# A change to a kernel

A Trainium2 kernel in raw Bass for eight cores. Each change is traced through the code before it is run; then its result is given, and at the end why.

## The inputs

From the reference program:

~~~python
kernel_name = 'mk_seq_postln_d1_jaxref_2048_0b6d9c'
~~~

The reference program's inputs, by name, type and shape, before any split over the cores:

~~~text
L0_attn_x: float32 [4, 2048, 2048]
L0_attn_w_q: float32 [2048, 2048]
L0_attn_w_k: float32 [2048, 2048]
L0_attn_w_v: float32 [2048, 2048]
L0_attn_w_o: float32 [2048, 2048]
L0_attn_gate: float32 [1]
L0_attn_memories: float32 [4, 2048, 2048]
L0_attn_memory_norms: float32 [4, 2048]
L0_ffn_w_up: float32 [4096, 2048]
L0_ffn_w_down: float32 [2048, 4096]
~~~

## The kernel

This version passes the check below. Parts that the changes do not touch are left out, as marked.

~~~python
import math
import numpy as np
import ml_dtypes
from contextlib import ExitStack
import concourse.bass as bass
import concourse.mybir as mybir
from concourse.bass_utils import run_bass_kernel_spmd
F32 = mybir.dt.float32
BF16 = mybir.dt.bfloat16
F8 = mybir.dt.float8e4
ALU = mybir.AluOpType
AX = mybir.AxisListType
AF = mybir.ActivationFunctionType
BF = ml_dtypes.bfloat16
D = 2048
S = 2048
M4 = 4
DI = 4096
NCK = 16
NCI = 32
OWN = 1024
CH = 512
ATT_SCALE = float(128) ** -0.5
# ... lines 24 to 26 left out
Q_EPS = 1e-5
NB8 = 8
QUNITS = ([(oc, 0) for oc in range(4)] + [(oc, 1) for oc in range(4)]
          + [(oc, lc) for oc in range(4, NCK) for lc in (0, 1)]
          + [(oc, lc) for oc in range(NCK) for lc in (2, 3)])
# ... lines 32 to 40 stand in the diff
        return [("m", 0, ss) for ss in FIRST_MEM.get(step, [])]
# ... lines 42 to 56 stand in the diff
    xB = dt("xB", [4 * 128, NCK * CH], F32, kind="ExternalInput")
    x_own = dt("x_own", [OWN, D], F32, kind="ExternalInput")
# ... lines 59 to 64 left out
    wupB = dt("wupB", [8 * 128, NCK * CH], F32, kind="ExternalInput")
    wdnB = dt("wdnB", [4 * 128, NCI * CH], F32, kind="ExternalInput")
# ... lines 67 to 73 left out
    wup8 = dt("wup8", [8 * 128, NCK * CH], F8, kind="Internal")
    wdn8 = dt("wdn8", [4 * 128, NCI * CH], F8, kind="Internal")
    x2d = dt("x2d", [OWN, D], F32, kind="Internal")
    sigd = dt("sigd", [NCK * 128, OWN], BF16, kind="Internal")
    root = ExitStack()
    with root:
        def sem(name):
            return root.enter_context(nc.semaphore(name))
        base = (int(nc.sbuf_base) + 31) // 32 * 32
        def tile(name, parts, cols, dtype, at):
            return nc.alloc_sbuf_tensor_at(name, [parts, cols], dtype, offset=base + at)
        idb = tile("idb", 128, 128, BF16, 212544)
        onerf = tile("onerf", 1, 128, F32, 212000)
        onecf = tile("onecf", 128, 1, F32, 211968)
        gb = tile("gb", 128, 2, F32, 211680)
# ... lines 89 to 91 left out
        swpart = tile("swpart", 128, 128, F32, 210816)
        swr = tile("swr", 1, 8, F32, 210464)
        mntf = tile("mntf", 128, NCK * M4, F32, 210176)
        mntb = tile("mntb", 128, NCK * M4, BF16, 210048)
        xTb = tile("xTb", 128, NCK * S, BF16, 0)
        wq = [tile("wq%d" % i, 128, NCK * 128, BF16, (131072 if i < 8 else 32768) + 4096 * i) for i in range(NCK)]
        qT = tile("qT", 128, NCK * OWN, BF16, 98304)
# ... lines 99 to 101 left out
        sig = [tile("sig%d" % i, 128, CH, BF16, 184320 + 1024 * i) for i in range(3)]
        maskb = tile("maskb", 128, 256, BF16, 187392)
        nmax = tile("nmax", 128, 4, F32, 187904)
        den = tile("den", 128, 4, F32, 187936)
        rden = tile("rden", 128, 4, F32, 187968)
# ... lines 107 to 109 left out
        swst = [tile("swst%d" % i, 128, 1024, F32, 188416 + 4096 * i) for i in range(4)]
        rawT = tile("rawT", 4, OWN, F32, 204800)
        kw = tile("kw", 128, NCK * 256, BF16, 131072)
# ... lines 113 to 129 stand in the diff
        xq = tile("xq", 128, D, BF16, 204800)
        xqT = tile("xqT", 128, 8 * D, BF16, 65536)
        wup = [tile("wup%d" % j, 128, NCK * CH, F8, 131072 + 8192 * j if j < 6 else 98304 + 8192 * (j - 6))
               for j in range(8)]
        wdn = [tile("wdn%d" % u, 128, NCI * CH, F8, at) for u, at in enumerate((65536, 81920, 114688, 98304))]
# ... lines 135 to 137 left out
        rq = [tile("rq0", 128, 1024, BF16, 204800), tile("rq1", 128, 1024, BF16, 206848)]
        rqT = [tile("rqT%d" % ss, 128, DI, BF16, 8192 * ss) for ss in range(8)]
# ... lines 140 to 146 stand in the diff
        pm = tile("pm", 128, 16, F32, 209376)
        c8 = [tile("c8_%d" % i, 128, 8, F32, 209440 + 32 * i) for i in range(17)]
        (ve1, sd1, rs1, nb1, mx1, qs1, f1, rm2, hm2, ih2, s2c, hh2, f2, ve2, sd2, rs2, nb2) = c8
        ps_all = root.enter_context(nc.psum_tensor("ps_all", [128, 4096], F32))
        ps = [ps_all[:, i * 512:(i + 1) * 512] for i in range(8)]
        psb_all = ps_all.bitcast(BF16)
        psb = [psb_all[:, i * 1024:(i + 1) * 1024] for i in range(8)]
        v_own, s_own = sem("v_own"), sem("s_own")
        owned = {"v": 0, "s": 0}
        def vset(ins):
            owned["v"] += 1
            ins.then_inc(v_own, 1)
            nc.vector.wait_ge(v_own, owned["v"])
# ... lines 160 to 166 left out
        wq_in = [sem("wq_in%d" % i) for i in range(NCK)]
        k_in, v_in, sig_in = sem("k_in"), sem("v_in"), sem("sig_in")
        sw_in = [sem("sw_in%d" % i) for i in range(4)]
        mem_in = [sem("mem_in%d" % i) for i in range(4)]
# ... lines 171 to 185 stand in the diff
        wo_in = [sem("wo_in%d" % i) for i in range(4)]
        wu_in = [sem("wu_in%d" % i) for i in range(8)]
        wd_in = [sem("wd_in%d" % i) for i in range(4)]
        x2_in = [sem("x2_in%d" % i) for i in range(4)]
        xr_in, x2_st = [sem("xr_in0"), sem("xr_in1")], [sem("x2_st0"), sem("x2_st1")]
        out_st = [sem("out_st%d" % i) for i in range(4)]
        cell_mm, cell_ev = sem("cell_mm"), sem("cell_ev")
        l1a_v, l1_s, l1b_v, x2_s, l1c_v, mag_s, xq_v = (
            sem(n) for n in ("l1a_v", "l1_s", "l1b_v", "x2_s", "l1c_v", "mag_s", "xq_v"))
        xt_in, rt_in = sem("xt_in"), [sem("rt_in0"), sem("rt_in1")]
        s2_v, sq_s, rq_v = (sem(n) for n in ("s2_v", "sq_s", "rq_v"))
        l2a_v, l2_s, l2b_v, ob_s = (sem(n) for n in ("l2a_v", "l2_s", "l2b_v", "ob_s"))
        WO, UP, DN = 0, 32, 96
# ... lines 199 to 236 stand in the diff
                    g.dma_start(xTb[:, lc * 8192 + dq * 2048: lc * 8192 + (dq + 1) * 2048],
                                xB.ap()[lc * 128:(lc + 1) * 128, dq * 2048:(dq + 1) * 2048]
                                ).then_inc(x_in[lc] if lc else x0_in[dq], 16)
# ... lines 240 to 266 left out
                                ).then_inc(mem_in[mem_slot(k)], 16)
            def sigma(dcs):
# ... lines 269 to 278 stand in the diff
            sigma(range(8, 12))
            g.wait_ge(ac_mm, CELL["o", 55, 0] + 1)
            sigma(range(12, 16))
            g.wait_ge(ac_mm, CELL["v", 7, 15] + 1)
# ... lines 283 to 289 left out
            for ht in range(4):
                g.wait_ge(m_mm, (8 * 12, 8 * 13, 8 * 14, 8 * 14)[ht])
                if ht == 3:
                    g.wait_ge(m_ev, 24)
                for dq in range(4):
# ... lines 295 to 307 stand in the diff
                g.wait_ge(x2_s, b + 1)
                g.dma_start(x2d.ap()[b * 128:(b + 1) * 128, :], yb[b % 2][:]).then_inc(x2_st[b % 2], 16)
            for b in range(6):
# ... lines 311 to 313 left out
                g.dma_start(yb[b % 2][:], x_own.ap()[(b + 2) * 128:(b + 3) * 128, :]).then_inc(xr_in[b % 2], 16)
            keep(6)
            g.wait_ge(cell_mm, UP)
# ... lines 317 to 331 stand in the diff
                if ss >= 4:
                    g.wait_ge(out_st[ss % 4], 16)
                g.dma_start(yd[ss % 4][:], x2d.ap()[ss * 128:(ss + 1) * 128, :]).then_inc(x2_in[ss % 4], 16)
        def sync_program(sy):
            for dst, given in ((idb, identb), (onerf, onesrf), (onecf, onescf), (id4, ident4),
# ... lines 337 to 385 stand in the diff
            for i in range(4):
                sy.wait_ge(out_st[i], 32)
        def tensor_program(t):
            def raw(n):
# ... lines 390 to 397 stand in the diff
                    t.wait_ge(q_ev, n - 3)
                if lc:
                    t.wait_ge(x_in[lc], 64)
                for dc in range(NCK):
                    if n == 0 and dc % 4 == 0:
                        t.wait_ge(x0_in[dc // 4], 16)
                    mm = t.matmul(ps[n % 4][:, 0:CH], wq[oc][:, dc * 128:(dc + 1) * 128],
# ... lines 405 to 417 stand in the diff
                dst = free_cell(("k", p, n))
                for dc in range(NCK):
                    mm = t.matmul(dst[:, 0:CH], kw[:, dc * 256 + hip * 128: dc * 256 + hip * 128 + 128],
# ... lines 421 to 423 left out
            def values(p, kb):
                t.wait_ge(v_in, 16 * (p + 1))
                dst = free_cell(("v", p, kb))
                c0 = (kb // 4) * 8192 + (kb % 4) * 128
                for dc in range(NCK):
                    mm = t.matmul(dst[:, 0:256], xTb[:, c0 + dc * CH: c0 + dc * CH + 128],
                                  vw[:, dc * 256:(dc + 1) * 256], start=(dc == 0), stop=(dc == NCK - 1))
                mm.then_inc(ac_mm, 1)
# ... lines 432 to 438 stand in the diff
                    for oc in range(NCK):
                        mm = t.matmul(ps[0][0:1, 0:M4], sbarF[:, oc:oc + 1], mntf[:, oc * M4:(oc + 1) * M4],
                                      start=(oc == 0), stop=(oc == NCK - 1))
                    mm.then_inc(rel_mm, 1)
# ... lines 443 to 452 left out
            def retrieve(k, ss, dst):
                for dc in range(NCK):
                    mm = t.matmul(dst[:, 0:CH], sigT[:, dc * OWN + ss * 128: dc * OWN + (ss + 1) * 128],
                                  memt[mem_slot(k)][:, dc * CH:(dc + 1) * CH],
                                  start=(dc == 0), stop=(dc == NCK - 1))
                return mm
            def scored(step):
                p, h, j = step // 16, step // 8, step % 8
# ... lines 461 to 507 stand in the diff
                    if kind == "k":
# ... lines 509 to 511 left out
                    else:
# ... lines 513 to 531 stand in the diff
                t.wait_ge(m_ev, 32 * (oc // 4 + 1) - 8)
                if oc >= 2:
                    t.wait_ge(t_ev, oc - 1)
                for ss in range(8):
                    c0 = ss * CH + (oc % 4) * 128
# ... lines 537 to 568 left out
            for ss in range(8):
                for ht in range(4):
# ... lines 571 to 573 left out
                    if ss == 0:
                        t.wait_ge(m_ev, 120)
# ... lines 576 to 581 stand in the diff
                    c = UP + 8 * ss + j
                    dst = cell_bank(c)
# ... lines 584 to 603 left out
        def scalar_program(s):
            s.wait_ge(const_in, 112)
            s.activation(rr[0:1, 15:16], gb[0:1, 0:1], AF.Sigmoid).then_inc(g_sig, 1)
            for n in range(NQ):
                s.wait_ge(q_mm, n + 1)
                if n >= 2:
                    s.wait_ge(q_ev, n - 1)
                s.activation(qneg[n % 2][:], ps[n % 4][:, 0:CH], AF.Relu, scale=-1.0).then_inc(q_relu, 1)
                s.wait_ge(q_relu, n + 1)
                s.activation(qexp[n % 2][:], qneg[n % 2][:], AF.Exp, scale=-1.0).then_inc(q_exp, 1)
# ... lines 614 to 620 stand in the diff
                elif kind == "m":
                    s.wait_ge(ac_mm, i + 1)
                    s.activation(acc[0][:, n * CH:(n + 1) * CH], bank[:, 0:CH], AF.Copy,
                                 scale=coefb[:, n * M4:n * M4 + 1]).then_inc(ac_ev, 1)
                    return
                elif kind == "v":
                    dst, given = vv[p % 2][:, n * 256:(n + 1) * 256], bank[:, 0:256]
                elif kind == "o":
# ... lines 629 to 647 stand in the diff
            for n in range(8):
                taken(("k", 0, n))
# ... lines 650 to 661 stand in the diff
                    taken(cells.pop(0))
# ... lines 663 to 676 stand in the diff
                s.activation(sd1[:, b:b + 1], ve1[:, b:b + 1], AF.Sqrt).then_inc(l1_s, 1)
# ... lines 678 to 697 left out
        def vector_program(v):
# ... lines 699 to 725 stand in the diff
            vset(v.tensor_reduce(sbarF[:], sbar[:].rearrange("p (c l) -> p c l", l=4), AX.X, ALU.add))
# ... lines 727 to 732 left out
            vset(v.reduce_max(rr[0:1, 4:5], rr[0:1, 0:M4], AX.X))
            v.tensor_single_scalar(rr[0:1, 5:9], rr[0:1, 0:M4], rr[0:1, 4:5], ALU.subtract).then_inc(rel_v, 1)
            v.wait_ge(rel_exp, 1)
# ... lines 736 to 741 stand in the diff
            vset(v.tensor_single_scalar(coefb[:], ps[3][:, 0:8 * M4], ATT_EPS, ALU.max))
            vset(v.reciprocal(coefb[:], coefb[:]))
# ... lines 744 to 750 left out
            def divided(step):
                c = step % 4
# ... lines 753 to 801 stand in the diff
                cols = slice(oc * OWN, (oc + 1) * OWN)
                v.wait_ge(t_mm, oc + 1)
                v.scalar_tensor_tensor(lsT[:, cols], psb[6 + oc % 2][:, 0:1024], gb[:, 0:1], lsT[:, cols],
                                       ALU.mult, ALU.add).then_inc(t_ev, 1)
            v.wait_ge(ac_ev, len(CELL))
            for i in range(120):
# ... lines 808 to 818 left out
                else:
                    if et:
                        v.wait_ge(t_mm, 4 * et)
                    v.scalar_tensor_tensor(mtok[:, ss * CH:(ss + 1) * CH], ps[i % 6][:, 0:CH], coef, sums,
                                           ALU.mult, ALU.add).then_inc(m_ev, 1)
                if k >= 4 and m == 0 and ss >= 2 and ss % 2 == 0:
# ... lines 825 to 833 stand in the diff
                c = WO + 4 * ss + ht
                y = yb[ss % 2][:, ht * CH:(ht + 1) * CH]
                if ht == 0:
# ... lines 837 to 871 left out
            for ss in range(8):
                for ht in range(4):
# ... lines 874 to 879 stand in the diff
                if j == 0 and ss >= 1:
                    v.wait_ge(sq_s, 4 * ss - 4)
                    v.wait_ge(x2_st[0], 64)
# ... lines 883 to 904 left out
            for ss in range(8):
                for j in range(8):
                    up_cell(ss, j)
                    if ss == 0 and j < 4:
# ... lines 909 to 914 stand in the diff
                y = yd[ss % 4][:, u * CH:(u + 1) * CH]
# ... lines 916 to 950 left out
    other = np.full((128, 128), -1e9 if h == 0 else 0.0)
    return np.concatenate([tri, other], axis=1).astype(BF)
# ... lines 953 to 963 left out
def _blocked(w, width):
    rows, cols = w.shape
    b = w.reshape(rows // 128, 128, cols // width, width).transpose(2, 1, 0, 3)
    return np.ascontiguousarray(b.reshape(cols // width * 128, rows // 128 * width))
def kernel(**inputs):
# ... lines 969 to 971 left out
    shared = {
        "wqB": _blocked(f32("L0_attn_w_q").T, 128),
        "wkB": _blocked(f32("L0_attn_w_k").T, 256),
        "wvB": _blocked(f32("L0_attn_w_v").T, 256),
        "woB": _blocked(f32("L0_attn_w_o").T, CH),
        "wupB": _blocked(f32("L0_ffn_w_up").T, CH),
# ... lines 978 to 986 left out
    for core in range(8):
        h = core % 2
# ... lines 989 to 995 stand in the diff
    outp = np.empty((4, S, D), np.float32)
    for core in range(8):
        outp[core // 2, own_rows(core % 2)] = np.asarray(res.results[core]["out"])
    return outp
~~~

## The check

Each version is built for the chip and then run in the instruction-level simulator with its race detector on. The run must end, and the outputs must be finite and agree with the reference within bounds. A version can fail by a data race, a semaphore race, a deadlock, NaN or inf, wrong values, a read of memory that it has not written, or a refusal by the build. The simulator fills memory that was never written with NaN and refuses most reads of bytes that still belong to an earlier tile. The race detector takes semaphore waits and drains, with what follows from them, as order. Queue order serves between TensorE's matmuls and transposes, except in the row-tile case below; on another engine it does not order a compute instruction's write after an earlier compute instruction's read, whatever the distance. It also counts as data races, when nothing orders them, two engines on one PSUM bank and 32-partition quadrant, reads included; two matmuls from different row tiles of one tiling mode into one bank and quadrant; and two Pool instructions in which different Q7 cores both read or both write the same 16 partitions, the cores being counted from each operand's start partition. A wait on an engine's compute instruction covers its earlier compute instructions. Most reads of SBUF or PSUM bytes last written under another tensor's name are refused, padding included.

## Change 1, to the kernel above

~~~diff
--- before.py
+++ after.py
@@ -32,9 +32,12 @@
 NQ = len(QUNITS)
 NPAIR = 8
 NSTEP = 16 * NPAIR
-MAG_Q, MAG_KV = 48, 14
-SUM_STEP, THR_STEP, PIECE_STEP, LAST_PAIR = 45, 47, 50, 112
-FIRST_MEM = {123: [0], 124: [1], 125: [2], 126: [3], 127: [4], 128: [5], 129: [6, 7]}
+MAG_Q, MAG_KV = 57, 5
+SUM_STEP, THR_STEP, PIECE_STEP = 5, 7, 10
+S_BANKS = ((0, 1), (1, 1), (2, 2), (4, 2), (0, 3), (3, 3), (0, 4), (2, 4))
+LAG = 4
+LAST_PAIR = 112
+FIRST_MEM = {123: [0], 124: [1], 125: [2], 126: [3], 127: [4], 128: [5], 129: [6], 130: [7]}
 def beside(step):
     p, t = divmod(step, 16)
     if step >= NSTEP or (t >= 8 and p == NPAIR - 1):
@@ -42,15 +45,23 @@
     return [("v", p, t), ("v", p, 8 + t)] if t < 8 else [("k", p + 1, t - 8)]
 def cell_order():
     cells = [("k", 0, n) for n in range(8)]
-    for step in range(NSTEP + 2):
+    for step in range(NSTEP + LAG):
         cells += beside(step)
-        if step % 2 and step >= 3:
-            cells.append(("o", (step - 3) // 2, 0))
+        if step % 2 and step > LAG:
+            cells.append(("o", (step - LAG - 1) // 2, 0))
         if step in (SUM_STEP, THR_STEP):
             cells.append(("w", step, 0))
     return {c: i for i, c in enumerate(cells)}
 CELL = cell_order()
-NA, NP = 30, 64
+NA, NM, NP = 48, 64, 128
+def pieces_a(step):
+    return max(0, min(NA, (step - PIECE_STEP + 1) * NA // 98))
+def pieces_m(i):
+    return NA + max(0, min(NM - NA, (i - 2) // 3))
+def mags_m(i):
+    return 64 + max(0, min(64, (i - 5) * 64 // 104))
+def pieces_u(c):
+    return NM + max(0, min(NP - NM, (c - 1) * 64 // 59))
 def build_program():
     nc = bass.Bass("TRN2", target_bir_lowering=False)
     dt = nc.dram_tensor
@@ -113,17 +124,21 @@
         vw = tile("vw", 128, NCK * 256, BF16, 139264)
         kT = [tile("kT0", 128, 2 * S, BF16, 147456), tile("kT1", 128, 2 * S, BF16, 65536)]
         vv = [tile("vv0", 128, 16 * 256, BF16, 155648), tile("vv1", 128, 16 * 256, BF16, 73728)]
-        pt = [tile("pt0", 128, 16 * 256, BF16, 81920), tile("pt1", 128, 16 * 256, BF16, 90112)]
-        pp = [tile("pp%d" % i, 128, S, BF16, 163840 + 4096 * i) for i in range(3)]
+        pt = [tile("pt%d" % i, 128, 16 * 256, BF16, at) for i, at in enumerate((81920, 90112, 176128))]
+        pp = [tile("pp%d" % i, 128, S, BF16, at) for i, at in enumerate((163840, 167936, 172032, 204800))]
         sigT = tile("sigT", 128, NCK * OWN, BF16, 131072)
         ring = (0, 16384, 32768, 188416)
         memt = [tile("mem%d" % i, 128, NCK * CH, BF16, at) for i, at in enumerate(ring)]
         acc = [tile("acc0", 128, 8 * CH, F32, 49152), tile("acc1", 128, 8 * CH, F32, 81920)]
         mtok = tile("mtok", 128, 8 * CH, BF16, 65536)
-        wstA = [tile("wstA0", 128, 2048, F32, 188416), tile("wstA1", 128, 2048, F32, 196608)]
-        wstM = [tile("wstM0", 128, 2048, F32, 163840), tile("wstM1", 128, 2048, F32, 73728)]
-        tnb = tile("tnb", 128, 2048, BF16, 176128)
-        tout = [tile("tout0", 128, 2048, F8, 180224), tile("tout1", 128, 2048, F8, 182272)]
+        staging = []
+        for at in (188416, 163840, 114688):
+            late = 8192 if at == 163840 else 12288
+            staging.append(([tile("wst0_%d" % at, 128, 1024, F32, at), tile("wst1_%d" % at, 128, 1024, F32, at + 4096)],
+                            tile("tnb_%d" % at, 128, 1024, BF16, at + late),
+                            [tile("tout0_%d" % at, 128, 1024, F8, at + late + 2048),
+                             tile("tout1_%d" % at, 128, 1024, F8, at + late + 3072)]))
+        swdn = [tile("swdn%d" % i, 128, 1024, F32, at) for i, at in enumerate((73728, 77824, 176128, 180224))]
         wos = [tile("wos%d" % i, 128, NCK * CH, BF16, 16384 * i) for i in range(4)]
         yb = [tile("yb0", 128, D, F32, 180224), tile("yb1", 128, D, F32, 188416)]
         mag = tile("mag", 128, D, F32, 196608)
@@ -140,7 +155,7 @@
         yd = [tile("yd%d" % i, 128, D, F32, 131072 + 8192 * i) for i in range(4)]
         magc = tile("magc", 128, 1, F32, 208896)
         sw4 = tile("sw4", 128, 4, F32, 208928)
-        swupb, swdnb, thrup, thrdn = (sw4[:, i:i + 1] for i in range(4))
+        swupb, thrup, swdnb, thrdn = (sw4[:, i:i + 1] for i in range(4))
         st1 = tile("st1", 128, 48, F32, 209056)
         mv1 = tile("mv1", 128, 16, F32, 209248)
         mv2 = tile("mv2", 128, 16, F32, 209312)
@@ -171,15 +186,15 @@
         q_mm, q_cp, q_ev, q_relu, q_exp, raw_mm, raw_v = (
             sem(n) for n in ("q_mm", "q_cp", "q_ev", "q_relu", "q_exp", "raw_mm", "raw_v"))
         sig_st = [sem("sig_st%d" % i) for i in range(3)]
-        s_mm, mx_v, p_s, n_v, tb_mm, pt_ev = (
-            sem(n) for n in ("s_mm", "mx_v", "p_s", "n_v", "tb_mm", "pt_ev"))
+        s_mm, mx_v, p_s, n_v = (sem(n) for n in ("s_mm", "mx_v", "p_s", "n_v"))
+        pt_in = [sem("pt_in%d" % i) for i in range(4)]
         ac_mm, ac_ev = sem("ac_mm"), sem("ac_ev")
         g_sig, g_mm, g_v, sw_red = (sem(n) for n in ("g_sig", "g_mm", "g_v", "sw_red"))
         sg_all = sem("sg_all")
         rel_mm, rel_v, rel_exp, wt_v, wt_mm = (sem(n) for n in ("rel_mm", "rel_v", "rel_exp", "wt_v", "wt_mm"))
         rawt_mm, coef_v = sem("rawt_mm"), sem("coef_v")
         m_mm, m_ev = sem("m_mm"), sem("m_ev")
-        swred_v, swsc_v = sem("swred_v"), sem("swsc_v")
+        swred_v, swsc_v, sw_mm = sem("swred_v"), sem("swsc_v"), sem("sw_mm")
         t_mm, t_ev = sem("t_mm"), sem("t_ev")
         wt_in, wt_st = [sem("wt_in0"), sem("wt_in1")], [sem("wt_st0"), sem("wt_st1")]
         th_v = sem("th_v")
@@ -199,38 +214,29 @@
         def bank_of(c):
             return 2 + c % 6
         def piece(i):
-            if i < 32:
-                j, c = divmod(i, 4)
-                return wup8, wupB, j, c * 2048
-            u, c = divmod(i - 32, 8)
-            return wdn8, wdnB, u, c * 2048
-        def pieces_m(i):
-            return NA + max(0, min(NP - NA, (NP - NA) * (i - 4) // 96))
+            if i < 64:
+                j, c = divmod(i, 8)
+                return wup8, wupB, j, c * 1024
+            u, c = divmod(i - 64, 16)
+            return wdn8, wdnB, u, c * 1024
+        def stage_of(i):
+            return staging[0 if i < NA else 1 if i < NM else 2]
         def mem_slot(k):
             return k % 4 if k else 3
         def mem_full(k):
             return 16 * 4 * len([i for i in range(k + 1) if mem_slot(i) == mem_slot(k)])
-        areas, last_in, before = [], {0: -1, 1: -1}, []
+        last_in, score_pieces = [-1] * 6, []
         for step in range(NSTEP):
-            j = step % 8
-            area = (0, 1) if j >= 4 else (step % 2,)
-            areas.append(area)
-            before.append(max(last_in[a] for a in area))
-            for a in area:
-                last_in[a] = step
+            first, number = S_BANKS[step % 8]
+            banks = range(first, first + number)
+            score_pieces.append(sorted(((b, last_in[b]) for b in banks), key=lambda it: it[1]))
+            for b in banks:
+                last_in[b] = step
         def scores(step):
-            n = 128 * (step % 8 + 1)
-            if len(areas[step]) == 2:
-                return ps_all[:, 0:2048].rearrange("p (w c) -> p w c", w=2)[:, :, 0:n]
-            a = areas[step][0] * 1024
-            return ps_all[:, a:a + 1024].rearrange("p (w c) -> p w c", w=2)[:, :, 0:n]
-        pieces_of, piece_end = [], []
-        for step in range(NSTEP):
-            blocks = 2 * (step % 8 + 1)
-            first = piece_end[-1] if piece_end else 0
-            todo = [(s0, min(s0 + 8, blocks)) for s0 in range(0, blocks, 8)]
-            pieces_of.append([(first + i, s0, s1) for i, (s0, s1) in enumerate(todo)])
-            piece_end.append(first + len(todo))
+            a = S_BANKS[step % 8][0] * CH
+            return ps_all[:, a:a + 256 * (step % 8 + 1)]
+        def own_half(cols):
+            return cols.rearrange("p (b w c) -> p b w c", w=2, c=128)[:, :, 0, :]
         def pool_program(g):
             def chunk(lc):
                 for dq in range(4):
@@ -269,10 +275,11 @@
                 for dc in dcs:
                     g.dma_start(sigT[:, dc * OWN:(dc + 1) * OWN], sigd.ap()[dc * 128:(dc + 1) * 128, :]
                                 ).then_inc(sig_in, 16)
-            g.wait_ge(th_v, NA)
+            g.wait_ge(wt_st[0], 16 * (NA // 2))
+            g.wait_ge(wt_st[1], 16 * (NA // 2))
             memory(0)
             for i in range(3):
-                g.wait_ge(sig_st[i], 16 * len(range(i, 32, 3)))
+                g.wait_ge(sig_st[i], 16 * len(range(i, NQ, 3)))
             g.wait_ge(ac_mm, CELL["k", 7, 7] + 1)
             sigma(range(0, 4))
             g.wait_ge(s_mm, LAST_PAIR)
@@ -295,13 +302,13 @@
                     g.dma_start(wos[ht][:, dq * 2048:(dq + 1) * 2048],
                                 woB.ap()[ht * 128:(ht + 1) * 128, dq * 2048:(dq + 1) * 2048]
                                 ).then_inc(wo_in[ht], 16)
-            g.wait_ge(th_v, NP)
-            g.wait_ge(wt_st[0], 16 * (NP // 2))
-            g.wait_ge(wt_st[1], 16 * (NP // 2))
+            g.wait_ge(sw_red, 128)
             for b in range(2):
                 if b:
                     g.wait_ge(m_mm, 120)
                 g.dma_start(yb[b][:], x_own.ap()[b * 128:(b + 1) * 128, :]).then_inc(xr_in[b], 16)
+            g.wait_ge(wt_st[0], 16 * (NM // 2))
+            g.wait_ge(wt_st[1], 16 * (NM // 2))
             for j in range(6):
                 g.dma_start(wup[j][:], wup8.ap()[j * 128:(j + 1) * 128, :]).then_inc(wu_in[j], 16)
             def keep(b):
@@ -317,15 +324,21 @@
             for j in (6, 7):
                 g.dma_start(wup[j][:], wup8.ap()[j * 128:(j + 1) * 128, :]).then_inc(wu_in[j], 16)
             keep(7)
+            def made(n):
+                g.wait_ge(wt_st[0], 16 * (n // 2))
+                g.wait_ge(wt_st[1], 16 * (n // 2))
             g.wait_ge(cell_mm, UP + 32)
+            made(NM + 16)
             g.dma_start(wdn[0][:], wdn8.ap()[0:128, :]).then_inc(wd_in[0], 16)
+            g.wait_ge(cell_mm, UP + 48)
+            made(NM + 24)
+            g.dma_start(wdn[1][:, 0:8192], wdn8.ap()[128:256, 0:8192]).then_inc(wd_in[1], 16)
+            made(NP)
             g.dma_start(wdn[2][:], wdn8.ap()[256:384, :]).then_inc(wd_in[2], 16)
-            g.wait_ge(cell_mm, UP + 48)
-            g.dma_start(wdn[1][:, 0:8192], wdn8.ap()[128:256, 0:8192]).then_inc(wd_in[1], 16)
+            g.wait_ge(x2_st[0], 64)
+            g.wait_ge(x2_st[1], 64)
             g.wait_ge(cell_mm, DN)
             g.dma_start(wdn[1][:, 8192:16384], wdn8.ap()[128:256, 8192:16384]).then_inc(wd_in[1], 16)
-            g.wait_ge(x2_st[0], 64)
-            g.wait_ge(x2_st[1], 64)
             g.dma_start(yd[0][:], x2d.ap()[0:128, :]).then_inc(x2_in[0], 16)
             g.dma_start(wdn[3][:], wdn8.ap()[384:512, :]).then_inc(wd_in[3], 16)
             for ss in range(1, 8):
@@ -337,49 +350,102 @@
                                (maskb, maskc), (mntf, mnB)):
                 sy.dma_start(dst[:], given.ap()).then_inc(const_in, 16)
             sy.dma_start(gb[0:1, 0:1], gate.ap()).then_inc(const_in, 16)
-            for n in range(32):
-                oc, lc = QUNITS[n]
-                sy.wait_ge(q_ev, n + 1)
-                sy.dma_start(sigd.ap()[oc * 128:(oc + 1) * 128, lc * CH:(lc + 1) * CH], sig[n % 3][:]
-                             ).then_inc(sig_st[n % 3], 16)
-            for i in range(128):
+            def fetch_magnitude(i):
                 buf = i % 4
+                if i < 64:
+                    rb, chb = divmod(i, 8)
+                    part, dst = wupB.ap()[rb * 128:(rb + 1) * 128, chb * 1024:(chb + 1) * 1024], swst[buf]
+                else:
+                    rb, chb = divmod(i - 64, 16)
+                    part, dst = wdnB.ap()[rb * 128:(rb + 1) * 128, chb * 1024:(chb + 1) * 1024], swdn[buf]
                 if i >= 4:
                     sy.wait_ge(sw_red, i - 3)
-                if i < 64:
-                    rb, chb = divmod(i, 8)
-                    part = wupB.ap()[rb * 128:(rb + 1) * 128, chb * 1024:(chb + 1) * 1024]
-                else:
-                    rb, chb = divmod(i - 64, 16)
-                    part = wdnB.ap()[rb * 128:(rb + 1) * 128, chb * 1024:(chb + 1) * 1024]
-                sy.dma_start(swst[buf][:], part).then_inc(sw_in[buf], 16)
-            sy.wait_ge(sw_red, 128)
+                sy.dma_start(dst[:], part).then_inc(sw_in[buf], 16)
+            fetched = 0
+            for n, (oc, lc) in enumerate(QUNITS):
+                sy.wait_ge(q_ev, n + 1)
+                sy.dma_start(sigd.ap()[oc * 128:(oc + 1) * 128, lc * 256:(lc + 1) * 256], own_half(sig[n % 3][:])
+                             ).then_inc(sig_st[n % 3], 16)
+                if n >= 20:
+                    while fetched < min(64, 4 + sum(1 + i % 2 for i in range(NQ - 38, n))):
+                        fetch_magnitude(fetched)
+                        fetched += 1
+            while fetched < 64:
+                fetch_magnitude(fetched)
+                fetched += 1
             def fetch(i):
                 kept, given, row, col = piece(i)
-                wst = wstA if i < NA else wstM
-                sy.dma_start(wst[i % 2][:], given.ap()[row * 128:(row + 1) * 128, col:col + 2048]
+                sy.dma_start(stage_of(i)[0][i % 2][:], given.ap()[row * 128:(row + 1) * 128, col:col + 1024]
                              ).then_inc(wt_in[i % 2], 16)
-            fetch(0)
-            fetch(1)
-            for i in range(NP):
+            def store(i):
                 kept, given, row, col = piece(i)
-                if i + 2 == NA:
-                    sy.wait_ge(n_v, NSTEP)
-                    sy.wait_ge(ac_mm, len(CELL))
                 sy.wait_ge(th_v, i + 1)
-                sy.dma_start(kept.ap()[row * 128:(row + 1) * 128, col:col + 2048], tout[i % 2][:]
+                sy.dma_start(kept.ap()[row * 128:(row + 1) * 128, col:col + 1024], stage_of(i)[2][i % 2][:]
                              ).then_inc(wt_st[i % 2], 16)
-                if i + 2 < NP:
-                    fetch(i + 2)
-            for ss in range(8):
+            def turn(step):
+                i, half = divmod(step, 2)
+                blocks = 2 * (step % 8 + 1)
+                sy.wait_ge(n_v, step + 1)
+                if i >= 3:
+                    sy.wait_ge(ac_mm, CELL["o", i - 3, 0] + 1)
+                dst = pt[i % 3][:, 0:blocks * 256].rearrange("p (c w) -> p c w", w=256)
+                sy.dma_start(dst[:, :, half * 128:(half + 1) * 128], pp[step % 4][:, 0:blocks * 128], transpose=True
+                             ).then_inc(pt_in[step % 4], 16)
+            stored = 0
+            for step in range(NSTEP + 1):
+                if step:
+                    turn(step - 1)
+                if step == THR_STEP:
+                    sy.wait_ge(sw_red, 64)
+                    fetch(0)
+                    fetch(1)
+                while stored < pieces_a(step):
+                    store(stored)
+                    if stored + 2 < NA:
+                        fetch(stored + 2)
+                    stored += 1
+            sy.wait_ge(ac_mm, len(CELL))
+            fetch(NA)
+            fetch(NA + 1)
+            for i in range(4):
+                fetch_magnitude(64 + i)
+            fetched = 68
+            for i in range(120):
+                while stored < pieces_m(i):
+                    store(stored)
+                    if stored + 2 < NM:
+                        fetch(stored + 2)
+                    stored += 1
+                while fetched < min(128, mags_m(i) + 4):
+                    fetch_magnitude(fetched)
+                    fetched += 1
+            def turn_x(ss):
                 sy.wait_ge(xq_v, ss + 1)
                 sy.dma_start(xqT[:, ss * D:(ss + 1) * D].rearrange("p (c w) -> p c w", w=128), xq[:], transpose=True
                              ).then_inc(xt_in, 16)
-            for n in range(32):
+            def turn_r(n):
                 ss, k = divmod(n, 4)
                 sy.wait_ge(rq_v, n + 1)
                 sy.dma_start(rqT[ss][:, k * 1024:(k + 1) * 1024].rearrange("p (c w) -> p c w", w=128), rq[n % 2][:],
                              transpose=True).then_inc(rt_in[n % 2], 16)
+            for ss in range(7):
+                turn_x(ss)
+            sy.wait_ge(cell_mm, UP)
+            fetch(NM)
+            fetch(NM + 1)
+            for c in range(64):
+                ss, j = divmod(c, 8)
+                if ss == 0 and j == 3:
+                    turn_x(7)
+                if ss and 1 <= j <= 4:
+                    turn_r(4 * (ss - 1) + j - 1)
+                while stored < pieces_u(c):
+                    store(stored)
+                    if stored + 2 < NP:
+                        fetch(stored + 2)
+                    stored += 1
+            for k in range(4):
+                turn_r(28 + k)
             for ss in range(8):
                 sy.wait_ge(ob_s, ss + 1)
                 sy.dma_start(out.ap()[ss * 128:(ss + 1) * 128, :], yd[ss % 4][:]).then_inc(out_st[ss % 4], 16)
@@ -390,8 +456,8 @@
                 oc, lc = QUNITS[n]
                 t.wait_ge(mn_in, 16)
                 t.wait_ge(q_ev, n + 1)
-                t.matmul(ps[6 + lc][0:M4, 0:CH], mntb[:, oc * M4:(oc + 1) * M4], sig[n % 3][:],
-                         start=(oc == 0), stop=(oc == NCK - 1)).then_inc(raw_mm, 1)
+                t.matmul(ps[4 + lc % 2][0:M4, (lc // 2) * 256:(lc // 2 + 1) * 256], mntb[:, oc * M4:(oc + 1) * M4],
+                         own_half(sig[n % 3][:]), start=(oc == 0), stop=(oc == NCK - 1)).then_inc(raw_mm, 1)
             for n, (oc, lc) in enumerate(QUNITS):
                 t.wait_ge(wq_in[oc], 16)
                 if n >= 4:
@@ -405,13 +471,13 @@
                                   xTb[:, lc * 8192 + dc * CH: lc * 8192 + (dc + 1) * CH],
                                   start=(dc == 0), stop=(dc == NCK - 1))
                 mm.then_inc(q_mm, 1)
-                if 2 <= n < 34:
+                if n >= 2:
                     raw(n - 2)
             def free_cell(cell):
                 i = CELL[cell]
                 if i >= 2:
                     t.wait_ge(ac_ev, i - 1)
-                return ps[4 + i % 2]
+                return ps[6 + i % 2]
             def keys(p, n):
                 hip, st = divmod(n, 4)
                 t.wait_ge(k_in, 16 * (p + 1))
@@ -432,7 +498,8 @@
             for n in range(8):
                 keys(0, n)
                 if n == 1:
-                    t.wait_ge(q_ev, NQ)
+                    raw(NQ - 2)
+                    raw(NQ - 1)
                     t.wait_ge(g_sig, 1)
                     t.matmul(ps[2][:, 0:1], onerf[:, :], rr[0:1, 15:16], start=True, stop=True).then_inc(g_mm, 1)
                     t.wait_ge(sg_all, 1)
@@ -461,47 +528,35 @@
                 n = 128 * (j + 1)
                 if step % 16 == 0:
                     t.wait_ge(ac_ev, CELL["k", p, 7] + 1)
-                if before[step] >= 0:
-                    t.wait_ge(p_s, before[step] + 1)
-                dst = scores(step)
+                first = S_BANKS[j][0]
                 k0 = (h % 2) * S
                 qq = qT[:, h * OWN + j * 128: h * OWN + (j + 1) * 128]
-                for w in range(2):
-                    for c0 in range(0, n, CH):
-                        c1 = min(n, c0 + CH)
-                        t.matmul(dst[:, w, c0:c1], qq, kT[p % 2][:, k0 + w * OWN + c0: k0 + w * OWN + c1],
-                                 start=True, stop=(c1 < n))
-                for w in range(2):
-                    mm = t.matmul(dst[:, w, n - 128:n], idb[:], maskb[:, w * 128:(w + 1) * 128],
-                                  start=False, stop=True)
+                for b, last in score_pieces[step]:
+                    c0 = (b - first) * CH
+                    c1 = min(c0 + CH, 2 * n)
+                    if last >= 0:
+                        t.wait_ge(p_s, last + 1)
+                    mm = t.matmul(ps[b][:, 0:c1 - c0], qq, kT[p % 2][:, k0 + c0: k0 + c1],
+                                  start=True, stop=(c1 < 2 * n))
+                    if c1 == 2 * n:
+                        mm = t.matmul(ps[b][:, c1 - c0 - 256:c1 - c0], idb[:], maskb[:], start=False, stop=True)
                 mm.then_inc(s_mm, 1)
-            def weights_turned(step):
-                n = 128 * (step % 8 + 1)
-                t.wait_ge(n_v, step + 1)
-                for b, s0, s1 in pieces_of[step]:
-                    if b >= 2:
-                        t.wait_ge(pt_ev, b - 1)
-                    for s_ in range(s0, s1):
-                        c0 = (s_ % 2) * n + (s_ // 2) * 128
-                        mm = t.transpose(psb[6 + b % 2][:, (s_ - s0) * 128:(s_ - s0 + 1) * 128],
-                                         pp[step % 3][:, c0:c0 + 128], idb[:])
-                    mm.then_inc(tb_mm, 1)
             def outputs(i):
                 h, two = divmod(i, 4)
                 p = h // 2
                 step = 2 * i + 1
-                t.wait_ge(pt_ev, piece_end[step])
+                for st in (step - 1, step):
+                    t.wait_ge(pt_in[st % 4], 16 * (st // 4 + 1))
                 t.wait_ge(ac_ev, CELL["v", p, 8 + 2 * two + 1] + 1)
                 dst = free_cell(("o", i, 0))
                 blocks = 4 * two + 4
                 for s_ in range(blocks):
-                    kb = (s_ % 2) * 8 + s_ // 2
                     c0 = 0 if s_ < blocks - 2 else 128
-                    mm = t.matmul(dst[:, c0:256], vv[p % 2][:, kb * 256 + (h % 2) * 128: kb * 256 + (h % 2) * 128 + 128],
-                                  pt[i % 2][:, s_ * 256 + c0:(s_ + 1) * 256],
+                    mm = t.matmul(dst[:, c0:256], vv[p % 2][:, s_ * 256 + (h % 2) * 128: s_ * 256 + (h % 2) * 128 + 128],
+                                  pt[i % 3][:, s_ * 256 + c0:(s_ + 1) * 256],
                                   start=(s_ == 0), stop=(s_ == blocks - 1))
                 mm.then_inc(ac_mm, 1)
-            for step in range(NSTEP + 2):
+            for step in range(NSTEP + LAG):
                 if step < NSTEP:
                     scored(step)
                 for kind, p_, n in beside(step):
@@ -513,19 +568,16 @@
                         t.wait_ge(sig_in, 256)
                         t.wait_ge(mem_in[mem_slot(0)], mem_full(0))
                         retrieve(0, n, free_cell(("m", 0, n))).then_inc(ac_mm, 1)
-                if 1 <= step <= NSTEP:
-                    weights_turned(step - 1)
-                if step % 2 and step >= 3:
-                    outputs((step - 3) // 2)
+                if step % 2 and step > LAG:
+                    outputs((step - LAG - 1) // 2)
                 if step == SUM_STEP:
                     t.wait_ge(swred_v, 1)
                     dst = free_cell(("w", step, 0))
-                    t.matmul(dst[0:1, 0:1], pm[:, 0:1], onecf[:, 0:1], start=True, stop=True)
-                    t.matmul(dst[0:1, 1:2], pm[:, 1:2], onecf[:, 0:1], start=True, stop=True).then_inc(ac_mm, 1)
+                    t.matmul(dst[0:1, 0:1], pm[:, 0:1], onecf[:, 0:1], start=True, stop=True).then_inc(ac_mm, 1)
                 if step == THR_STEP:
                     t.wait_ge(swsc_v, 1)
                     dst = free_cell(("w", step, 0))
-                    t.matmul(dst[:, 0:4], onerf[:, :], swr[0:1, 2:6], start=True, stop=True).then_inc(ac_mm, 1)
+                    t.matmul(dst[:, 0:2], onerf[:, :], swr[0:1, 2:4], start=True, stop=True).then_inc(ac_mm, 1)
             t.wait_ge(p_s, NSTEP)
             t.wait_ge(ac_ev, len(CELL))
             def turned(oc):
@@ -576,6 +628,12 @@
                         t.wait_ge(wo_in[ht], 64)
                     cell_bank(c)
                     projected(ss, ht, range(NCK)).then_inc(cell_mm, 1)
+                    if c == 4:
+                        t.wait_ge(swred_v, 2)
+                        t.matmul(ps[0][0:1, 0:1], pm[:, 1:2], onecf[:, 0:1], start=True, stop=True).then_inc(sw_mm, 1)
+                    if c == 8:
+                        t.wait_ge(swsc_v, 2)
+                        t.matmul(ps[0][:, 0:2], onerf[:, :], swr[0:1, 6:8], start=True, stop=True).then_inc(sw_mm, 1)
             for ss in range(8):
                 t.wait_ge(xt_in, 16 * (ss + 1))
                 for j in range(8):
@@ -614,7 +672,7 @@
             def taken(cell):
                 kind, p, n = cell
                 i = CELL[cell]
-                bank = ps[4 + i % 2]
+                bank = ps[6 + i % 2]
                 if kind == "k":
                     hip, st = divmod(n, 4)
                     dst, given = kT[p % 2][:, hip * S + st * CH: hip * S + (st + 1) * CH], bank[:, 0:CH]
@@ -629,19 +687,9 @@
                     h, two = divmod(p, 4)
                     dst, given = lsT[:, h * OWN + two * 256: h * OWN + (two + 1) * 256], bank[:, 0:256]
                 if kind == "w":
-                    dst, given = (swr[0:1, 0:2], bank[0:1, 0:2]) if p == SUM_STEP else (sw4[:, 0:4], bank[:, 0:4])
+                    dst, given = (swr[0:1, 0:1], bank[0:1, 0:1]) if p == SUM_STEP else (sw4[:, 0:2], bank[:, 0:2])
                 s.wait_ge(ac_mm, i + 1)
                 s.activation(dst, given, AF.Copy).then_inc(ac_ev, 1)
-            def weights_taken(step):
-                i, half = divmod(step, 2)
-                for b, s0, s1 in pieces_of[step]:
-                    s.wait_ge(tb_mm, b + 1)
-                    if i >= 2:
-                        s.wait_ge(ac_mm, CELL["o", i - 2, 0] + 1)
-                    dst = pt[i % 2][:, s0 * 256:s1 * 256].rearrange("p (c w) -> p c w", w=256)
-                    s.activation(dst[:, :, half * 128:(half + 1) * 128],
-                                 psb[6 + b % 2][:, 0:(s1 - s0) * 128].rearrange("p (c w) -> p c w", w=128), AF.Copy
-                                 ).then_inc(pt_ev, 1)
             def rel_weights():
                 s.wait_ge(rel_v, 1)
                 s.activation(rr[0:1, 9:13], rr[0:1, 5:9], AF.Exp).then_inc(rel_exp, 1)
@@ -650,12 +698,10 @@
                 if n == 1:
                     rel_weights()
             s.wait_ge(coef_v, 8)
-            for step in range(NSTEP + 3):
+            for step in range(NSTEP + LAG + 1):
                 cells = beside(step)
-                if 2 <= step <= NSTEP + 1:
-                    weights_taken(step - 2)
-                if step % 2 == 0 and step >= 4:
-                    taken(("o", (step - 4) // 2, 0))
+                if step % 2 == 0 and step > LAG + 1:
+                    taken(("o", (step - LAG - 2) // 2, 0))
                 if step - 1 in (SUM_STEP, THR_STEP):
                     taken(("w", step - 1, 0))
                 if len(cells) == 2 and step < NSTEP:
@@ -663,14 +709,13 @@
                 if step < NSTEP:
                     n = 128 * (step % 8 + 1)
                     s.wait_ge(mx_v, step + 1)
-                    if step >= 3:
-                        s.wait_ge(tb_mm, piece_end[step - 3])
-                    s.activation(pp[step % 3][:, 0:2 * n].rearrange("p (w c) -> p w c", w=2), scores(step), AF.Exp,
+                    if step >= 4:
+                        s.wait_ge(pt_in[step % 4], 16 * (step // 4))
+                    s.activation(pp[step % 4][:, 0:2 * n], scores(step), AF.Exp,
                                  bias=nmax[:, step % 4:step % 4 + 1], accum_out=den[:, step % 4:step % 4 + 1]
                                  ).then_inc(p_s, 1)
                 for cell in cells:
                     taken(cell)
-            s.wait_ge(th_v, NP)
             for b in range(8):
                 y = yb[b % 2][:]
                 s.wait_ge(l1a_v, b + 1)
@@ -699,27 +744,22 @@
             def magnitude(i):
                 buf = i % 4
                 v.wait_ge(sw_in[buf], 16 * (i // 4 + 1))
-                v.reduce_sum(swpart[:, i:i + 1], swst[buf][:], AX.X, apply_absolute_value=True
+                v.reduce_sum(swpart[:, i:i + 1], (swst if i < 64 else swdn)[buf][:], AX.X, apply_absolute_value=True
                              ).then_inc(sw_red, 1)
             mags = 0
             for n, (oc, lc) in enumerate(QUNITS):
-                if lc < 2:
-                    v.wait_ge(q_relu, n + 1)
-                    v.tensor_single_scalar(qT[:, oc * OWN + lc * CH: oc * OWN + (lc + 1) * CH],
-                                           ps[n % 4][:, 0:CH], ATT_SCALE, ALU.mult).then_inc(q_cp, 1)
+                v.wait_ge(q_relu, n + 1)
+                v.tensor_single_scalar(
+                    qT[:, oc * OWN + lc * 256: oc * OWN + (lc + 1) * 256].rearrange("p (b c) -> p b c", c=128),
+                    own_half(ps[n % 4][:, 0:CH]), ATT_SCALE, ALU.mult).then_inc(q_cp, 1)
                 v.wait_ge(q_exp, n + 1)
                 if n >= 3:
                     v.wait_ge(q_ev, n - 2)
-                    v.wait_ge(raw_mm, min(32, n - 2))
-                    v.wait_ge(sig_st[n % 3], 16 * len(range(n % 3, min(n, 32), 3)))
+                    v.wait_ge(raw_mm, n - 2)
+                    v.wait_ge(sig_st[n % 3], 16 * (n // 3))
                 v.scalar_tensor_tensor(sig[n % 3][:], ps[n % 4][:, 0:CH], 0.0, qexp[n % 2][:], ALU.max, ALU.add,
                                        accum_out=sbar[:, oc * 4 + lc: oc * 4 + lc + 1]).then_inc(q_ev, 1)
-                if n == 34:
-                    v.wait_ge(raw_mm, 32)
-                    for lc_ in range(2):
-                        v.tensor_copy(rawT[0:M4, lc_ * CH:(lc_ + 1) * CH], ps[6 + lc_][0:M4, 0:CH]
-                                      ).then_inc(raw_v, 1)
-                for _ in range(1 + n % 2 if n >= NQ - 32 else 0):
+                for _ in range(1 + n % 2 if n >= NQ - 38 else 0):
                     magnitude(mags)
                     mags += 1
             v.wait_ge(q_ev, NQ)
@@ -736,6 +776,10 @@
             vset(v.reduce_sum(rr[0:1, 13:14], rr[0:1, 9:13], AX.X))
             vset(v.reciprocal(rr[0:1, 14:15], rr[0:1, 13:14]))
             v.tensor_single_scalar(rr[0:1, 9:13], rr[0:1, 9:13], rr[0:1, 14:15], ALU.mult).then_inc(wt_v, 1)
+            v.wait_ge(raw_mm, NQ)
+            for half in range(2):
+                v.tensor_copy(rawT[0:M4, :].rearrange("p (k h c) -> p h k c", k=2, h=2)[:, half],
+                              ps[4 + half][0:M4, 0:CH].rearrange("p (k c) -> p k c", k=2)).then_inc(raw_v, 1)
             v.wait_ge(wt_mm, 1)
             vset(v.tensor_copy(wtilb[:], ps[1][:, 0:M4]))
             v.wait_ge(rawt_mm, 1)
@@ -753,49 +797,45 @@
                 n = 128 * (step % 8 + 1)
                 v.wait_ge(p_s, step + 1)
                 vset(v.reciprocal(rden[:, c:c + 1], den[:, c:c + 1]))
-                v.tensor_scalar(pp[step % 3][:, 0:2 * n], pp[step % 3][:, 0:2 * n], rden[:, c:c + 1], gb[:, 1:2],
+                v.tensor_scalar(pp[step % 4][:, 0:2 * n], pp[step % 4][:, 0:2 * n], rden[:, c:c + 1], gb[:, 1:2],
                                 ALU.mult, ALU.mult).then_inc(n_v, 1)
-            def mean_parts():
-                v.wait_ge(sw_red, 128)
-                vset(v.reduce_sum(pm[:, 0:1], swpart[:, 0:64], AX.X))
-                v.reduce_sum(pm[:, 1:2], swpart[:, 64:128], AX.X).then_inc(swred_v, 1)
-            def thresholds():
-                v.wait_ge(ac_ev, CELL["w", SUM_STEP, 0] + 1)
-                vset(v.tensor_scalar(swr[0:1, 2:4], swr[0:1, 0:2], 1.0 / (D * DI), Q_EPS, ALU.mult, ALU.max))
-                v.tensor_single_scalar(swr[0:1, 4:6], swr[0:1, 2:4], 0.5, ALU.mult).then_inc(swsc_v, 1)
-            def ternary_half(n):
-                i, second = divmod(n, 2)
-                thr = thrup if i < 32 else thrdn
-                wst = (wstA if i < NA else wstM)[i % 2]
-                if not second:
-                    v.wait_ge(wt_in[i % 2], 16 * (i // 2 + 1))
-                    if i:
-                        v.wait_ge(th_v, i)
-                    vset(v.tensor_scalar(tnb[:], wst[:], -1.0, thr, ALU.mult, ALU.is_gt))
-                else:
-                    if i >= 2:
-                        v.wait_ge(wt_st[i % 2], 16 * (i // 2))
-                    v.scalar_tensor_tensor(tout[i % 2][:], wst[:], thr, tnb[:],
-                                           ALU.is_gt, ALU.subtract, saturate=False).then_inc(th_v, 1)
-            halves = 0
+            def mean_parts(k):
+                v.wait_ge(sw_red, 64 * (k + 1))
+                v.reduce_sum(pm[:, k:k + 1], swpart[:, 64 * k:64 * (k + 1)], AX.X).then_inc(swred_v, 1)
+            def threshold(total, c):
+                vset(v.tensor_scalar(swr[0:1, c:c + 1], total, 1.0 / (D * DI), Q_EPS, ALU.mult, ALU.max))
+                v.tensor_single_scalar(swr[0:1, c + 1:c + 2], swr[0:1, c:c + 1], 0.5, ALU.mult).then_inc(swsc_v, 1)
+            def ternary(i):
+                thr = thrup if i < 64 else thrdn
+                wst, tnb, tout = stage_of(i)
+                v.wait_ge(wt_in[i % 2], 16 * (i // 2 + 1))
+                if i:
+                    v.wait_ge(th_v, i)
+                vset(v.tensor_scalar(tnb[:], wst[i % 2][:], -1.0, thr, ALU.mult, ALU.is_gt))
+                if i >= 2:
+                    v.wait_ge(wt_st[i % 2], 16 * (i // 2))
+                v.scalar_tensor_tensor(tout[i % 2][:], wst[i % 2][:], thr, tnb[:],
+                                       ALU.is_gt, ALU.subtract, saturate=False).then_inc(th_v, 1)
+            pieces = 0
             for step in range(NSTEP):
                 c = step % 4
                 v.wait_ge(s_mm, step + 1)
-                v.tensor_reduce(nmax[:, c:c + 1], scores(step), AX.XY, ALU.max, negate=True).then_inc(mx_v, 1)
+                v.tensor_reduce(nmax[:, c:c + 1], scores(step), AX.X, ALU.max, negate=True).then_inc(mx_v, 1)
                 if step:
                     divided(step - 1)
-                for _ in range(min(2 if step % 8 < 4 else 1, 128 - mags)):
+                if mags < 64:
                     magnitude(mags)
                     mags += 1
                 if step == SUM_STEP - 1:
-                    mean_parts()
+                    mean_parts(0)
                 if step == SUM_STEP + 1:
-                    thresholds()
+                    v.wait_ge(ac_ev, CELL["w", SUM_STEP, 0] + 1)
+                    threshold(swr[0:1, 0:1], 2)
                 if step == PIECE_STEP - 1:
                     v.wait_ge(ac_ev, CELL["w", THR_STEP, 0] + 1)
-                if step >= PIECE_STEP and halves < 2 * NA:
-                    ternary_half(halves)
-                    halves += 1
+                while pieces < pieces_a(step):
+                    ternary(pieces)
+                    pieces += 1
             divided(NSTEP - 1)
             v.memset(magc[:], MAGIC)
             def gated(oc):
@@ -825,9 +865,13 @@
                     gated(k - 4 + ss // 2 - 1)
                 if k >= 4 and m == 1 and ss == 0:
                     gated(k - 5 + 3)
-                for piece_ in range(pieces_m(i), pieces_m(i + 1)):
-                    ternary_half(2 * piece_)
-                    ternary_half(2 * piece_ + 1)
+                while pieces < pieces_m(i):
+                    ternary(pieces)
+                    pieces += 1
+                while mags < mags_m(i):
+                    magnitude(mags)
+                    mags += 1
+            mean_parts(1)
             for oc in range(12, 16):
                 gated(oc)
             def wo_cell(ss, ht):
@@ -874,6 +918,12 @@
                     wo_cell(ss, ht)
                     if ss:
                         ln1_step(ss - 1, ht)
+                    if ss == 1 and ht == 1:
+                        v.wait_ge(sw_mm, 1)
+                        threshold(ps[0][0:1, 0:1], 6)
+                    if ss == 2 and ht == 1:
+                        v.wait_ge(sw_mm, 2)
+                        vset(v.tensor_copy(sw4[:, 2:4], ps[0][:, 0:2]))
                 ln1_moments(ss)
             def up_cell(ss, j):
                 c = UP + 8 * ss + j
@@ -909,6 +959,9 @@
                         ln1_step(7, j)
                     if ss and 1 <= j <= 4:
                         r_whole(ss - 1, j - 1)
+                    while pieces < pieces_u(8 * ss + j):
+                        ternary(pieces)
+                        pieces += 1
                 r_scale(ss)
             def down_cell(ss, u):
                 c = DN + 4 * ss + u
@@ -989,7 +1042,7 @@
         own, other = own_rows(h), own_rows(1 - h)
         xb = xall[core // 2]
         in_maps.append({
-            **shared, "xB": _blocked(xb[np.concatenate([own, other])].T, CH), "x_own": f32c(xb[own]),
+            **shared, "xB": _blocked(xb[np.stack([own.reshape(8, 128), other.reshape(8, 128)], 1).reshape(-1)].T, CH), "x_own": f32c(xb[own]),
             "gate": gaten, "maskc": _mask(h), **cst,
         })
     res = run_bass_kernel_spmd(nc, in_maps, core_ids=list(range(8)))
~~~

### Trace

1. Hunks in order.
- Constants: `MAG_Q`, `SUM_STEP`, `S_BANKS`, `LAG`, `FIRST_MEM`, `cell_order`, piece schedules of 1024 columns.
- Tiles: three `pt`, four `pp`, `staging` at 188416/163840/114688, `swdn`; `sw4` columns reordered.
- Semaphores: `pt_in`, `sw_mm` come; `tb_mm`, `pt_ev` go.
- Scores become contiguous columns over banks 0-5; cells move to banks 6 and 7.
- Pool: waits on `wt_st`, `sw_red`, `made`. Sync: magnitude fetches, `turn`, pieces. Tensor: `raw`, `scored`, `outputs`, `sw_mm` matmuls. Scalar: `weights_taken` and `th_v` wait removed. Vector: `own_half`, rawT copy, `mean_parts`, `threshold`, `ternary`. Host: `xB` interleaves own and other blocks.

2. Do the interleaved columns keep the numbers? A chunk of 512 holds own, other, own, other. `own_half` takes 2x128 columns into `qT` at `lc * 256`, own blocks 2lc and 2lc+1. Step j covers 256(j+1) keys; `maskb` falls on the last 256, own block then other block. `vv` is indexed by `s_` directly, as `values` makes blocks in the same order. The order agrees.

3. Raw sums: lc 0 and 2 share bank 4, lc 1 and 3 bank 5. By `QUNITS`, lc 0 finishes at n=31 and lc 2 starts at n=33. The later `start` clears the bank's bits, but the Trainium skill's PSUM page says data stay, so the finished half survives. The rawT copy waits `raw_mm, NQ` and maps half and k to token k*512+half*256, which is lc*256.

4. The sig ring: unit n waits `raw_mm, n - 2` and `sig_st` at `16 * (n // 3)`. n=3 needs raw 0 and one store; n=63 needs 61 and 21 stores. Both are the slot's prior uses.

5. `own_half` operands: the sigd store has a [128,256] side and a [128,2,128] side, and the raw matmul a 256-column output against a 2x128 moving operand. Element counts agree, and steps are within a partition. Whether the builder insists on equal shapes is not printed; no finding follows.

6. Magnitudes: the Q loop gives 19*1+19*2=57. `mean_parts(0)` at step 4 waits `sw_red` 64; steps 0-4 add at most 5, giving 62. Is this a deadlock? `MAG_KV` is 5, its use left out. In the passing version 48 plus the 69 of steps 0-44 is 117, under the 128 waited, so the 14 of `MAG_KV` must run in left-out lines. Here 57+5=62, and step 1 reaches 64. Fetch i waits `sw_red, i - 3`, at most 60 at i=63, reached before step 0. This closes.

7. Banks: j=0..7 take 0; 1; 2-3; 4-5; 0-2; 3-5; 0-3; 2-5. Each bank waits `p_s` of its last step, so step 6 waits step 5 for bank 3. Within a bank the score is followed by the mask with `start=False`; the bits are set. The last issued matmul carries `s_mm`, and matmuls complete in order. First use of banks 2-5 at steps 2 and 3 has no `p_s` wait: is it after vector's read of `ps[3]` and of raw banks? Step 1's cell 10 waits `ac_ev` 9, which scalar gives after `coef_v, 8`. Ordered. Step 1's bank 1 against the `wtilb` copy rests on left-out lines; step 0 of the passing version already wrote bank 1 without a `p_s` wait.

8. Values before outputs: o(1) at step 7 needs v 0-7, yet waits only v 11 by name. With cells v7=x, v15=x+1, o=x+2, `free_cell` waits `ac_ev` x+1, which covers v7. o(0) at step 5 needs v0-3, and o(2) at step 9 comes after all v. No gap, though narrowly.

9. `turn`: step s waits `n_v` s+1, writes `pt[i%3]` after o(i-3), and increments `pt_in[s%4]`. Scalar's Exp at step 4 waits `pt_in[0]` 16, so two increments of one slot are never in flight. For step 127 the wait in `outputs` is 16*32=512. All transposes are on the SP stream, so the DMA page's warning about two transposing streams is not met.

10. Cycles: scalar step s needs turn s-4, in sync iteration s-3; the stores before it need vector step s-4 at most. Tensor's o at step t needs step t-4 turned. Cells w5 and w7 follow o0 and o1 in `cell_order`, tensor and scalar alike; w7 needs `swsc_v` from vector step 6, which needs scalar's w5 at step 6. The chain runs forward.

11. Pieces: `pieces_a` gives its first at step 12 and 48 at 107. Sync stores i after `th_v` i+1, then fetches i+2; vector waits `wt_in` and `wt_st` in the same step. `pieces_m` reaches 64 at i=50, `mags_m` 128 at i=109, `pieces_u` 128 at c=60. Sync mirrors each order: at c, turns before stores, as vector does ln1 and `r_whole` before `ternary`.

12. Bytes: staging 0 ends at 204800, over swst, fetched after `sw_red` 64; mem slot 3 waits both `wt_st` at 384. Staging 1 runs 163840-176128 over pp 0-2; swdn over vv1 and pt2; sync waits all `ac_mm` first, and tensor's waits on `pt_in` cover the turns. pp3 covers rawT; Exp comes after `coef_v`. Staging 2 runs 114688-131072, fetched after `cell_mm, UP`, and wdn2 waits `made(NP)`. yb0 waits `sw_red` 128, wup4-5 wait the stores of NM.

13. Removed scalar wait `th_v, NP`: mag covers mem slot 3 and old staging. `l1a_v` follows WO cells, after the memory matmuls and all staging-0 stores. Nothing is exposed.

14. Down thresholds: tensor c=4 waits `swred_v` 2, vector reads `ps[0]` after c=5; c=8 waits `swsc_v` 2, vector copies after c=9. WO banks are 2-7, so bank 0 is free. swr columns 6 and 7 fit eight, and sw4 is written before the first wdn piece.

15. Forecast: no fault is established. The riskiest access is o(1)'s read of v7, closed by `t.wait_ge(ac_ev, i - 1)`; the residual doubt is the builder's view of the unequal shapes in step 5. A pass is expected.

Verdict before the run: it passes the check (chance of passing: 75 in 100).

### Result

The version passed the check. It also gave the right result on a Trainium2 chip.

## Why change 1 passed

A near version failed with a data race:

~~~text
RaceCondition: Single-core race (core 0)
READ(pt0_98) without proper synchronization with prior op WRITE(pt0_98) that updates pt_in2 to 32, but this READ only waited on pt_in2 >= 16. The prior op is SDMA packets on HWDGE queue of SP (qSPDynamicHW) engines 0,1,2,3,4,5,6,7,8,9,10,11,12,13,14,15 (#141 on engine 0).
Prior Instruction I-737 :  SP DmaTransposeAnt out=[dt.bfloat16@pt0_98_set:[[4096, 128], [256, 14], [1, 128]]] in=[dt.bfloat16@pp2_103_set:[[2048, 128], [1, 1792]]] tile_src_rows=16 tile_src_cols=128  update:S[pt_in2]+=16
[cut]
~~~

From that version to this one:

~~~diff
--- before.py
+++ after.py
@@ -554,5 +554,5 @@
                     c0 = 0 if s_ < blocks - 2 else 128
                     mm = t.matmul(dst[:, c0:256], vv[p % 2][:, s_ * 256 + (h % 2) * 128: s_ * 256 + (h % 2) * 128 + 128],
-                                  pt[i % 2][:, s_ * 256 + c0:(s_ + 1) * 256],
+                                  pt[i % 3][:, s_ * 256 + c0:(s_ + 1) * 256],
                                   start=(s_ == 0), stop=(s_ == blocks - 1))
                 mm.then_inc(ac_mm, 1)
~~~

The easiest place to break is the ring of turned weights, which grew to three `pt` tiles. `turn` writes `pt[i % 3]` and, from i=3, waits `CELL["o", i - 3, 0] + 1`: it assumes the last reader of that tile was output i-3. The read in `outputs(i)` must therefore use `pt[i % 3]`, with its waits on `pt_in[st % 4]` for steps 2i and 2i+1.

The near version read `pt[i % 2]` there. Output 2 then reads pt0, while its own turns, steps 4 and 5, went to pt2. Step 6 (i=3) writes pt0 after output 0 only. The message's write fits: pp2, 14 blocks, `pt_in2` raised to 32, which is step 6. The reader had seen `pt_in2 >= 16`, from output 1's wait on step 2; output 2 waits only on `pt_in[0]` and `pt_in[1]`. The read is thus likely output 2, as the message cuts off before naming it. It would also take weights of output 0 or output 3, or older bytes (its 12 blocks reach past the 4 that output 0's turns wrote), in place of its own.

The rule is behind the message: a read needs a wait reaching the count its writer produces, or another wait or a drain from which the write's completion follows. The DMA page adds that only the full count means the data landed. With `pt[i % 3]`, outputs 0, 1, 2 read pt0, pt1, pt2, and step 6 follows the only earlier reader of pt0.

The trace in hindsight. The forecast was right. Step 9 came nearest: it gave the write `pt[i%3]` after o(i-3), and the `pt_in` counts, but never quoted the index that `outputs` reads, which is the line that decides; step 15 instead named v7 as the riskiest access. Step 3 is false: "lc 0 finishes at n=31 and lc 2 starts at n=33". By `QUNITS`, unit (15, 0) is n=30 and (0, 2) is n=32; the sequence, and so its finding, still holds. Steps 6, 7, 12 and 13 rested partly on left-out lines. The build settles step 5's doubt about unequal shapes, and the chip run gave the right result too.

To carry over. When a ring of buffers changes its depth, check that the writer's index, the reader's index and the distance in the reuse wait all use the new depth, by running the first reuse by hand.
